# A change to a kernel

A Trainium2 kernel in raw Bass. Each change is traced through the code before it is run; then its result is given, and at the end why.

## The inputs

From the reference program:

~~~python
kernel_name = 'mk_cond_seq_d2_seqx_r8_5b48ae'
~~~

The reference program's inputs, by name, type and shape:

~~~text
x: float32 [32, 128, 128]
cond_1024: float32 [32, 128]
mask_BxSxSx11_ik0: int32 [32, 128, 128, 11]
L0_cond_W_mod: float32 [128, 768]
L0_cond_b_mod: float32 [768]
L0_cond_W_qkv: float32 [128, 3072]
L0_cond_W_out: float32 [1024, 128]
L0_cond_b_out: float32 [128]
L0_cond_W1: float32 [128, 512]
L0_cond_b1: float32 [512]
L0_cond_W2: float32 [512, 128]
L0_cond_b2: float32 [128]
L1_cond_W_self: float32 [128, 256]
L1_cond_b_self: float32 [128]
L1_cond_w_bias: float32 [11]
L1_cond_b_bias: float32 []
L1_cond_Wq: float32 [2, 128, 128]
L1_cond_bq: float32 [2, 128]
L1_cond_Wk: float32 [2, 128, 128]
L1_cond_bk: float32 [2, 128]
L1_cond_Wout: float32 [2, 16, 8, 128]
L1_cond_bout: float32 [2, 128]
~~~

## The kernel

This version passes the check below. Parts that the changes do not touch are left out, as marked.

~~~python
import numpy as np
import concourse.bass as bass
from concourse import mybir
from contextlib import ExitStack
B, T, D = 32, 128, 128
PAIRS = B // 2
HEADS, DH = 16, 64
INNER = HEADS * DH
CHUNKS = INNER // 128
MLP = 512
MCH = MLP // 128
EPS = 1e-5
QSCALE = DH ** -0.5
NG = 20
L = 11
GH, GD = 16, 8
# ... lines 17 to 19 left out
BM = 2 * NG
# ... lines 21 to 29 left out
class Programs:
    def __init__(self, sync=None, gpsimd=None, tensor=None, scalar=None, vector=None, **parts):
        self.sync, self.gpsimd, self.tensor, self.scalar, self.vector = sync, gpsimd, tensor, scalar, vector
        self.parts = parts
class Step:
    def __init__(self, half, par):
        self.half, self.par, self.n = half, par, half * 2 + par
def zero_wait(eng, s, value):
    if not isinstance(value, int) or value > 0:
        eng.wait_ge(s, value)
KEPT = 12
def setup_phase(nc, g, a, ctx):
    def sb(name, shape, dt=F32):
        return ctx.enter_context(nc.sbuf_tensor(name, shape, dt))
    def sem(name):
        return ctx.enter_context(nc.semaphore(name))
# ... lines 46 to 54 left out
    rows = sb("rows_sb", [B, 128])
# ... lines 56 to 108 left out
    def gpsimd(pool):
        pool.memset(g.ident[:], 0.0).then_inc(ident_steps, 1)
        pool.wait_ge(ident_steps, 1)
        pool.affine_select(out=g.ident[:], in_=g.ident[:], compare_op=ALU.not_equal, fill=1.0, base=0,
                           pattern=[[-1, 128]], channel_multiplier=1).then_inc(ident_steps, 1)
# ... lines 114 to 116 left out
    def store_rows(pool):
        pool.wait_ge(g.row_steps, 1)
        pool.dma_start(g.rows_d, rows[:]).then_inc(rows_stored, 16)
# ... lines 120 to 132 left out
    def cast_w1(act):
        act.wait_ge(w1_loaded, 16)
        act.activation(g.w1_hi[:], w1_raw[:], ACT.Copy).then_inc(hi_ready, 1)
    def make_silu(dve):
# ... lines 137 to 141 left out
        dve.tensor_tensor(siluT[:], siluT[:], cT[:], ALU.mult).then_inc(silu_steps, 1)
# ... lines 143 to 155 left out
    def save_rows(dve):
# ... lines 157 to 159 left out
        dve.tensor_scalar(g.modT[:, :, 7], g.modT[:, :, 6], b_outT[:], None, ALU.mult).then_inc(g.gate_cols_made, 1)
        dve.wait_ge(rows_ready, 1)
        dve.tensor_copy(rows[:], row_ps).then_inc(g.row_steps, 1)
    def split(dve, k):
# ... lines 164 to 166 left out
        dve.scalar_tensor_tensor(out=g.wq_lo[:, cols], in0=w_raw[:, cols],
                                 scalar=QSCALE if n < 2 else 1.0,
                                 in1=g.wq_hi[:, cols].bitcast(F32),
                                 op0=ALU.mult, op1=ALU.subtract).then_inc(g.part_split[k], 1)
# ... lines 171 to 189 left out
    def wait_high(pe, steps):
        pe.wait_ge(hi_ready, steps)
    def wait_columns(pe, count):
        pe.wait_ge(cols_saved, count)
    return Programs(sync=sync, gpsimd=gpsimd, tensor=tensor, scalar=scalar, store_rows=store_rows, wait_rows=wait_rows,
# ... lines 195 to 200 left out
def edge_phase(nc, g, ctx):
    def sem(name):
        return ctx.enter_context(nc.semaphore(name))
# ... lines 204 to 216 left out
    MAIN = 16
# ... lines 218 to 220 left out
        at = bass.ds(i * TS, TS) if not isinstance(i, int) else slice(i * TS, i * TS + TS)
        return g.sums[:, which].rearrange("p (j t) -> p j t", j=CELLS // TS)[:, :, at]
    def load(sp, i):
        toks = bass.ds(i * TS, TS) if not isinstance(i, int) else slice(i * TS, i * TS + TS)
        sp.dma_start(raw[:, 0:BM, :].rearrange("p r l -> p (r l)"),
                     adj_p[i][:, :, 0:NG, :].rearrange("b t m l -> t b (m l)")).then_inc(cells_loaded, 16)
        for c in range(ROWCH):
            dst = raw[:, BM + c * TS:BM + c * TS + TS, :].rearrange("p t l -> p (t l)")
            rows = g.adj[8 * c:8 * c + 8, 0:MAIN, toks, :] if c < 4 else g.adj[:, MAIN:NG, toks, :]
            sp.dma_start(dst, rows.rearrange("b m t l -> b m (t l)")).then_inc(cells_loaded, 16)
    def cast(act, i):
        act.wait_ge(cells_loaded, i * (16 * LOADS) + 16 * LOADS)
        zero_wait(act, labels_summed, i)
        act.activation(val, raw, ACT.Copy).then_inc(cells_cast, 1)
# ... lines 235 to 237 left out
    def weigh(pool, i):
        pool.wait_ge(cells_summed, i + 1)
        pool.tensor_tensor(val, val, g.w_bias[:].unsqueeze(1).broadcast_to([128, CELLS, L]),
                           ALU.mult).then_inc(cells_weighted, 1)
# ... lines 242 to 252 left out
    def make_bias(dve):
        first = slice(0, PAIRS * BM)
        dve.tensor_scalar(off, g.sums[:, 0, first], 0.0, NEG, ALU.is_le, ALU.mult).then_inc(off_made, 1)
# ... lines 256 to 268 left out
        for src, at in from_rows(g.bank[0]):
# ... lines 270 to 273 left out
        for src, at in from_rows(g.bank[1]):
# ... lines 275 to 278 left out
    return Programs(load=load, wait_raw_free=wait_raw_free, cast=cast, sum_cells=sum_cells, weigh=weigh, sum_labels=sum_labels,
                    turn_sums=turn_sums, make_bias=make_bias,
                    make_turned_bias=make_turned_bias)
def attention_phase(nc, g, ctx, setup, ffn, graph, edges):
    def sb(name, shape, dt=F32):
        return ctx.enter_context(nc.sbuf_tensor(name, shape, dt))
    def sem(name):
        return ctx.enter_context(nc.semaphore(name))
# ... lines 287 to 339 left out
        bank = bank_of(s, name)
# ... lines 341 to 343 left out
        before = sum(1 for n in range(-1, s.n) for use in uses(n) if counted(use))
# ... lines 345 to 372 left out
    def wait_empty(eng, s, name):
        mine = 0 if name in ("xt0", "xt", "fed") else 1
        zero_wait(eng, bank_free[bank_of(s, name)], count_to(s, name, True) - mine)
# ... lines 376 to 386 left out
        at = bass.ds(s.n * 2, 2) if not isinstance(s.n, int) else slice(2 * s.n, 2 * s.n + 2)
# ... lines 388 to 403 left out
    def sync(sp):
        def body(s):
# ... lines 406 to 408 left out
            if at(s, PAIRS - 2):
                sp.wait_ge(x1_stored, (PAIRS - 3) * 16)
# ... lines 411 to 416 stand in the diff
                load_residual(sp, s)
            if more(s, 1):
# ... lines 419 to 437 left out
    def gpsimd(pool):
# ... lines 439 to 443 left out
        def normalise(s, half, b):
            pool.wait_ge(rsum_ready, unit_of(s, half, b) + 1)
            p = p_of(half, b)
            for grp in range(2):
                heads = slice(4 * grp, 4 * grp + 4)
                pool.tensor_tensor(p[:, heads, :], p[:, heads, :],
                                   p_rsum[:, b, heads].unsqueeze(2).broadcast_to([128, 4, T]),
                                   ALU.mult).then_inc(p_ready, 1)
        def body(s):
# ... lines 453 to 459 left out
            if at(s, PAIRS - 2):
                fed = ffn.parts["pool_steps"](pool)
                fed.set_constants()
# ... lines 463 to 466 left out
        setup.gpsimd(pool)
        pool.memset(ln_const[:, 0], EPS).then_inc(ln_const_set, 1)
# ... lines 469 to 475 stand in the diff
        def last_body():
            fed = ffn.parts["pool_steps"](pool)
# ... lines 478 to 487 left out
    def tensor(pe):
# ... lines 489 to 495 left out
        def project_qk(s, name, parts=(None, None)):
# ... lines 497 to 524 left out
        def scores(s, half, b):
# ... lines 526 to 528 left out
            zero_wait(pe, exp_done, unit_of(s, half, b) * 8 - 8)
            for j in range(4):
                for e in range(2):
                    rows = slice(64 * e, 64 * e + 64)
# ... lines 533 to 690 left out
        half, b = int(name[1]), "ab".index(name[2])
        return v[:, b, half * 512:half * 512 + 512]
    def scalar(act):
        def save(s, name):
            wait_full(act, s, name)
            bank = bank_of(s, name)
            act.activation(qk_dst(name) if name[0] == "q" else v_dst(name), work_ps[bank],
                           ACT.Copy).then_inc(bank_free[bank], 1)
        def save_turned(s, half, b):
# ... lines 700 to 702 left out
            act.activation(pT[b][:, 4:8, :].rearrange("p m t -> p (m t)"), work_ps[bank],
                           ACT.Copy).then_inc(bank_free[bank], 1)
        def exps(s, half, b, first, count):
# ... lines 706 to 708 left out
            for m in range(first, first + count):
                j, e = m // 2, m % 2
                act.activation(p[:, m, :], s_ps[b][:, e, j, :], ACT.Exp,
                               bias=neg_max[:, b, 4 * e + j:4 * e + j + 1],
                               accum_out=p_sum[:, b, m:m + 1]).then_inc(exp_done, 1)
        def body(s):
# ... lines 715 to 731 left out
            if at(s, 0):
                act.wait_ge(g.kept_loaded, KEPT * 16)
                act.activation(g.w_out_hi[:], g.w_out_raw, ACT.Copy).then_inc(w_out_high, 1)
# ... lines 735 to 749 left out
        def last_body():
# ... lines 751 to 767 left out
            for b in range(2):
                at_step, name = weighted_at(LAST, 1, b)
                wait_full(act, at_step, name)
                act.activation(oT_hi[:, 4:8, b, :],
                               work_ps[bank_of(at_step, name)].rearrange("p (c t) -> p c t", c=4),
                               ACT.Copy).then_inc(oT_high, 1)
# ... lines 774 to 789 left out
    def vector(dve):
# ... lines 791 to 799 left out
        def ln_apply(s):
            dve.wait_ge(ln_rstd_made, s.n + 1)
            for b in range(2):
                dve.tensor_scalar(xhat[:, b, :], x_in[:, b, :], meanvar[:, b, 0:1], rstd[:, b:b + 1],
                                  ALU.subtract, ALU.mult).then_inc(xhat_ready, 1)
# ... lines 805 to 868 left out
        def save_v(s, name):
            wait_full(dve, s, name)
            bank = bank_of(s, name)
            dve.tensor_copy(v_dst(name), work_ps[bank]).then_inc(bank_free[bank], 1)
        def body(s):
            prev, nxt, second = step_from(s, -1), step_from(s, 1), step_from(s, 2)
# ... lines 875 to 886 left out
            if more(s, 2):
                ln_moments(second)
                wait_moments(second)
# ... lines 890 to 966 left out
        part = setup.parts
# ... lines 968 to 977 left out
        part["wait_first_columns"](dve)
# ... lines 979 to 1003 left out
    return Programs(sync=sync, gpsimd=gpsimd, tensor=tensor, scalar=scalar, vector=vector,
                    store_last_x1=store_last_x1)
def step_from(s, k):
    return Step(s.half + (s.par + k) // 2, (s.par + k) % 2)
def more(s, k):
    return not isinstance(s.n, int) or 0 <= s.n + k < PAIRS
def at(s, n):
    return isinstance(s.n, int) and s.n == n
def ffn_phase(nc, g, ctx, graph, edges):
    def sb(name, shape, dt=F32):
        return ctx.enter_context(nc.sbuf_tensor(name, shape, dt))
    def sem(name):
        return ctx.enter_context(nc.semaphore(name))
    def sems(name):
        return [sem(f"{name}{n}") for n in range(2)]
# ... lines 1019 to 1038 left out
    out_ps = [g.bank[3][:, 512 * n:512 * n + 2 * T] for n in range(2)]
    x_loaded, res_loaded = sems("f_x_loaded"), sems("f_res_loaded")
# ... lines 1041 to 1054 left out
    out_full = sem("f_out_full")
# ... lines 1056 to 1068 left out
    pair = lambda n: Step(n // 2, n % 2)
    def turn_ps(s):
        return second_turn_ps if at(s, 1) else next_turn_ps
    def sync(sp, store_last_x1=None, steps=False):
# ... lines 1073 to 1089 left out
        run_bodies(sp, body, start=1)
    def gpsimd(pool, steps=False):
# ... lines 1092 to 1101 left out
        def set_constants():
# ... lines 1103 to 1122 left out
        begin = graph.parts["pool_steps"](pool)
# ... lines 1124 to 1130 left out
    def tensor(pe, steps=False):
        def turn(s, dst):
            pe.wait_ge(xhat_ready, s.n * 2 + 2)
            zero_wait(pe, modulated, s.n)
# ... lines 1135 to 1148 left out
        def output(s):
            pe.wait_ge(gelu_done, s.n * 4 + 4)
            zero_wait(pe, gated, s.n - 1)
# ... lines 1152 to 1154 left out
            last.then_inc(out_full, 1)
        def turn_back(s):
            pe.wait_ge(gated, s.n + 1)
            zero_wait(pe, x2_ready, s.n)
            for b in range(2):
                last = pe.transpose(back_ps[:, b * D:b * D + D], gatedT[:, b, :], g.ident[:])
# ... lines 1161 to 1168 left out
        if steps:
# ... lines 1170 to 1174 left out
        begin = graph.parts["tensor_steps"](pe)
# ... lines 1176 to 1183 left out
        edges.parts["turn_sums"](pe, 0)
        pe.wait_ge(gelu_done, PAIRS * 4)
        edges.parts["turn_sums"](pe, 1)
# ... lines 1187 to 1192 stand in the diff
        begin.affinity(pair(0), 0)
        begin.self_features(pair(1))
        output(pair(PAIRS - 1))
        begin.wait_keys(1)
        turn_back(pair(PAIRS - 2))
        begin.turn_self(pair(1))
        begin.turn_x(pair(2))
        turn_back(pair(PAIRS - 1))
# ... lines 1201 to 1206 stand in the diff
        act.activation(table_seen[:], g.b1T[:, 0:1], func).then_inc(inc, 1)
    def scalar(act, steps=False):
        def gelu(s, first):
            act.wait_ge(hid_full, s.n * 2 + (first // 2 + 1))
            for c in range(first, first + 2):
                act.activation(hT[:, s.par, c, :], hid_ps[s.par][:, c, :], ACT.Gelu,
                               bias=g.b1T[:, c:c + 1]).then_inc(gelu_done, 1)
        def modulate(s):
            act.wait_ge(mod_cols_ready, s.n + 1)
            act.wait_ge(turned, s.n + 1)
            zero_wait(act, xT_split, s.n * 2)
            for b in range(2):
                last = act.activation(xT[:, b, :], turn_ps(s)[:, b * T:b * T + T], ACT.Identity,
                                      scale=mod_cols[:, s.par, b, 3:4], bias=mod_cols[:, s.par, b, 2:3])
            last.then_inc(modulated, 1)
        def gate(s):
            act.wait_ge(gate_cols_ready, s.n + 1)
            act.wait_ge(out_full, s.n + 1)
            zero_wait(act, turned_back, s.n)
            for b in range(2):
                last = act.activation(gatedT[:, b, :], out_ps[s.par][:, b * T:b * T + T], ACT.Identity,
                                      scale=gate_cols[:, s.par, b, 4:5], bias=gate_cols[:, s.par, b, 5:6])
            last.then_inc(gated, 1)
        def body(s):
# ... lines 1231 to 1234 left out
            if at(s, PAIRS - 2):
                begin.save_xT(pair(0))
            gate(step_from(s, -1))
        if steps:
# ... lines 1239 to 1241 left out
        begin = graph.parts["scalar_steps"](act)
        run_bodies(act, body, stop=PAIRS - 1)
        gelu(pair(PAIRS - 1), 0)
        gelu(pair(PAIRS - 1), 2)
        begin.save_selfT(pair(0))
# ... lines 1247 to 1253 stand in the diff
        gate(pair(PAIRS - 1))
        begin.save_selfT(pair(1))
        begin.weights(pair(0), 0)
# ... lines 1257 to 1263 stand in the diff
            for b in range(2):
                dve.bn_stats(stats[:, b, :], x_in[:, s.par, b, :]).then_inc(stats_made, 1)
            dve.wait_ge(stats_made, s.n * 2 + 2)
# ... lines 1267 to 1269 left out
        def normalise(s):
            dve.wait_ge(rstd_made, s.n + 1)
            for b in range(2):
                dve.tensor_scalar(xhat[:, b, :], x_in[:, s.par, b, :], meanvar[:, b, 0:1], rstd[:, b:b + 1],
                                  ALU.subtract, ALU.mult).then_inc(xhat_ready, 1)
# ... lines 1275 to 1277 left out
        def split(s):
            flat = xT[:].rearrange("p b t -> p (b t)")
            dve.wait_ge(modulated, s.n + 1)
            zero_wait(dve, hid_full, s.n * 2)
# ... lines 1282 to 1284 left out
        def residual(s):
            flat = lambda t: t[:, s.par].rearrange("p b f -> p (b f)")
            dve.wait_ge(res_loaded[s.par], s.half * 16 + 16)
            zero_wait(dve, x2_stored[s.par], s.half * 16)
# ... lines 1289 to 1333 left out
        begin = graph.parts["vector_steps"](dve)
# ... lines 1335 to 1352 left out
    return Programs(sync=sync, gpsimd=gpsimd, tensor=tensor, scalar=scalar, vector=vector,
                    sync_steps=lambda sp: sync(sp, steps=True), pool_steps=lambda pool: gpsimd(pool, True),
# ... lines 1355 to 1357 left out
def graph_phase(nc, g, ctx, edges):
    def sb(name, shape, dt=F32):
        return ctx.enter_context(nc.sbuf_tensor(name, shape, dt))
    def sem(name):
        return ctx.enter_context(nc.semaphore(name))
    def sems(name):
        return [sem(f"{name}{n}") for n in range(2)]
    HC = 128 // NG
    KC = HC * NG
# ... lines 1367 to 1372 stand in the diff
    q_row = sb("g_q_row", [128, 2, 2, D])
    self_nat = sb("g_self", [128, 2, 2, D])
    self_b = sb("g_self_b", [128, 2, 2, D])
    b_gsum = sb("g_b_sum", [128, D])
    xT = sb("g_xT", [128, 2 * T])
    selfT = sb("g_selfT", [128, 2, T])
# ... lines 1379 to 1389 stand in the diff
    r_sum = sb("g_r_sum", [128, 2, 2, GH])
    o = g.late_outputs[:].rearrange("p (s b d f) -> p s b d f", s=2, b=2, d=2)
    o_sum = sb("g_o_sum", [128, 2, D])
    y = sb("g_y", [128, 2, 2, D])
    aff_ps = [g.bank[n][:].rearrange("p (s c) -> p s c", s=2)[:, :, 0:HM]
              .rearrange("p s (d h m) -> p s d h m", d=2, h=GH // 2) for n in range(2)]
# ... lines 1396 to 1407 stand in the diff
    q_full, q_saved = sem("g_q_full"), sem("g_q_saved")
    k_full, k_saved = sem("g_k_full"), sem("g_k_saved")
    v_full, v_saved = sem("g_v_full"), sem("g_v_saved")
# ... lines 1411 to 1415 left out
    shifted = sem("g_shifted")
    exp_done = sem("g_exp_done")
    wT_full = sems("g_wT_full")
    wT_saved = sems("g_wT_saved")
    out_full = sem("g_out_full")
    r_sum_ready = sem("g_r_sum_ready")
    o_ready = sem("g_o_ready")
    o_added = sem("g_o_added")
    y_ready = sem("g_y_ready")
    last_steps = sem("g_last_steps")
# ... lines 1426 to 1432 stand in the diff
        with eng.Fori(2, PAIRS // 2 - 2) as r:
            body(Step(r, 0))
            body(Step(r, 1))
        for n in range(PAIRS - 4, PAIRS + 1):
# ... lines 1437 to 1475 stand in the diff
                         g.rows_p[s.n].partition_broadcast(128)).then_inc(q_row_loaded[s.par], 16)
        def load_res(s):
# ... lines 1478 to 1486 left out
        def body(s):
# ... lines 1488 to 1490 left out
                load(step_from(s, 4))
            if more(s, -1):
# ... lines 1493 to 1498 stand in the diff
        for n in range(2):
            load_res(Step(0, n))
# ... lines 1501 to 1509 left out
    def gpsimd(pool, steps=False):
        def block_keys(s, b):
            if b == 0:
                pool.wait_ge(k_saved, s.n + 1)
            pool.tensor_tensor(k_block[:, s.par, b], g.blockmask[:].rearrange("p (h m) -> p h m", h=HALF).unsqueeze(1)
                               .broadcast_to([128, 2, HALF, NG]),
                               kT[:, :, b, :].unsqueeze(2).broadcast_to([128, 2, HALF, NG]),
                               ALU.mult).then_inc(k_block_ready, 1)
        def sum_outputs(s):
            pool.wait_ge(o_ready, unit_count(s, 1))
            zero_wait(pool, y_ready, s.n)
# ... lines 1521 to 1524 left out
        def finish(s):
            pool.wait_ge(rectified, s.n + 1)
            pool.wait_ge(res_loaded[s.par], s.half * 16 + 16)
            zero_wait(pool, y_stored[s.par], s.half * 16)
            pool.tensor_tensor(y[:, s.par], o_sum[:], x_res[:, s.par], ALU.add).then_inc(y_ready, 1)
        def add_output_bias(s):
            zero_wait(pool, o_added, s.n * 2 - 2)
            pool.wait_ge(self_saved, s.n + 1)
            pool.tensor_tensor(self_b[:, s.par], self_nat[:, s.par],
                               b_gsum[:].unsqueeze(1).broadcast_to([128, 2, D]), ALU.add).then_inc(self_b_ready, 1)
# ... lines 1535 to 1550 left out
    def tensor(pe, steps=False):
        def turn_x(s):
            pe.wait_ge(x_loaded[s.par], s.half * 16 + 16)
            zero_wait(pe, selfT_saved, s.n)
            if at(s, 1):
                pe.wait_ge(q_saved, 1)
            for b in range(2):
                last = pe.transpose(turns_ps[:, b * T:b * T + T], x_in[:, s.par, b, :], g.ident[:])
            last.then_inc(xT_full, 1)
        def self_features(s):
            pe.wait_ge(xT_saved, s.n + 1)
            zero_wait(pe, q_saved, s.n)
            for b in range(2):
                last = pe.matmul(turns_ps[:, b * D:b * D + D], xT[:, b * T:b * T + T], g.w_self[:, 0, :],
                                 start=True, stop=True)
            last.then_inc(self_full, 1)
        def turn_self(s):
            pe.wait_ge(self_saved, s.n + 1)
            for b in range(2):
                last = pe.transpose(turns_ps[:, b * T:b * T + T], self_nat[:, s.par, b, :], g.ident[:])
            last.then_inc(selfT_full, 1)
        def keys(s):
            pe.wait_ge(selfT_saved, s.n + 1)
            zero_wait(pe, wT_saved[0], unit_count(step_from(s, -2), 1))
            for d in range(2):
                last = pe.matmul(k_ps(s)[:, d * BM:d * BM + BM], g.gqk_w[:, 2 + d, :],
                                 selfT[:, :, 0:NG], start=True, stop=True)
            last.then_inc(k_full, 1)
        def queries(s):
            if more(s, 1) and not at(s, 0):
                pe.wait_ge(xT_saved, s.n + 2)
            for d in range(2):
# ... lines 1583 to 1598 stand in the diff
            pe.wait_ge(k_block_ready, unit_count(s, b))
            zero_wait(pe, shifted, unit_count(s, b) - 2)
            for d in range(2):
                for half in range(2):
                    rows = slice(64 * half, 64 * half + 64)
                    last = pe.matmul(aff_ps[b][:, half, d].rearrange("p h m -> p (h m)"), qT[rows, d, b, :],
                                     k_block[rows, s.par, b, d].rearrange("p h m -> p (h m)"), start=True, stop=True)
            last.then_inc(aff_full, 1)
        def turn_w(s, b):
            pe.wait_ge(exp_done, unit_count(s, b))
            if b == 0 and more(s, 1):
                pe.wait_ge(k_saved, s.n + 2)
            for d in range(2):
                zero_wait(pe, wT_saved[d], unit_count(s, b) - 1)
                flat = w[:, b, d].rearrange("p h m -> p (h m)")
                for c in range(GCH):
                    rows = min(KC, HM - c * KC)
                    last = pe.transpose(wT_ps[d][0:rows, c * T:c * T + T], flat[:, c * KC:c * KC + rows],
# ... lines 1617 to 1651 stand in the diff
                weights_v(s, 0)
            if second:
                turn_self(step_from(s, 2))
            if here:
                turn_w(s, 1)
            if at(s, PAIRS - 1):
# ... lines 1658 to 1676 stand in the diff
    def scalar(act, steps=False):
        def save_xT(s):
            act.wait_ge(xT_full, s.n + 1)
# ... lines 1680 to 1693 stand in the diff
                last = act.activation(qT[:, d].rearrange("p b t -> p (b t)"), turns_ps[:, d * 2 * T:d * 2 * T + 2 * T],
                                      ACT.Identity, bias=q_bias[:, d:d + 1], scale=GSCALE)
            last.then_inc(q_saved, 1)
        def save_k(s):
            zero_wait(act, k_block_ready, s.n * 2)
            act.wait_ge(k_full, s.n + 1)
            for d in range(2):
                last = act.activation(kT[:, d].rearrange("p b m -> p (b m)"), k_ps(s)[:, d * BM:d * BM + BM],
                                      ACT.Identity, bias=g.gqk_b[:, 2 + d:3 + d])
# ... lines 1703 to 1706 left out
        def weights(s, b):
            act.wait_ge(shifted, unit_count(s, b))
            flat = w[:, b].rearrange("p d h m -> p (d h m)")
            act.activation(flat, flat, ACT.Exp).then_inc(exp_done, 1)
        def save_wT(s, b):
            for d in range(2):
                act.wait_ge(wT_full[d], unit_count(s, b))
                full_rows = HM // KC
                act.activation(wT[:, d, 0:full_rows, :].rearrange("p c t -> p (c t)"),
                               wT_ps[d][0:KC, 0:full_rows * T], ACT.Copy)
                rest = HM - full_rows * KC
                act.activation(wT[0:rest, d, full_rows, :], wT_ps[d][0:rest, full_rows * T:GCH * T],
                               ACT.Copy).then_inc(wT_saved[d], 1)
        def body(s):
            here, nxt, second = more(s, 0), more(s, 1), more(s, 2)
            if here:
# ... lines 1723 to 1726 left out
            if second:
                save_selfT(step_from(s, 2))
            if here:
                save_wT(s, 1)
            if more(s, 3):
                save_xT(step_from(s, 3))
            if nxt:
                weights(step_from(s, 1), 0)
# ... lines 1735 to 1744 stand in the diff
        run_bodies(act, body)
    def vector(dve, steps=False):
# ... lines 1747 to 1749 left out
        def save_self(s):
            dve.wait_ge(g.rows_tested, s.n + 1)
            dve.wait_ge(q_row_loaded[s.par], s.half * 16 + 16)
            zero_wait(dve, self_b_ready, s.n - 1)
            dve.wait_ge(self_full, s.n + 1)
            for b in range(2):
                last = dve.scalar_tensor_tensor(out=self_nat[:, s.par, b, :], in0=q_row[:, s.par, b, :],
# ... lines 1757 to 1766 stand in the diff
                last = dve.tensor_tensor(aff_ps[b][:, half], aff_ps[b][:, half],
                                         g.sums[:, :, bias_at(s, b)].unsqueeze(2)
                                         .broadcast_to([128, 2, HALF, NG]), ALU.add)
# ... lines 1770 to 1772 left out
        def row_max(s, b):
            dve.wait_ge(biased, unit_count(s, b))
            dve.reduce_max(by_head(w_max[:, b]), by_half(aff_ps[b]), AX.X).then_inc(max_ready, 1)
        def shift_scores(s, b):
            dve.wait_ge(max_ready, unit_count(s, b))
            dve.tensor_tensor(w[:, b].rearrange("p d (s h) m -> p s d (h m)", s=2),
                              aff_ps[b].rearrange("p s d h m -> p s d (h m)"),
                              w_max[:, b].unsqueeze(2).broadcast_to([128, 2 * GH, NG]),
                              ALU.subtract).then_inc(shifted, 1)
        def invert_sums(s, b):
            dve.wait_ge(out_full, unit_count(s, b))
            dve.reciprocal(r_sum[:, b], out_ps[:, :, :, GD]).then_inc(r_sum_ready, 1)
        def save_out(s, b):
            dve.wait_ge(r_sum_ready, unit_count(s, b))
            dve.tensor_tensor(o[:, s.par, b].rearrange("p d (h v) -> p d h v", h=GH), out_ps[:, :, :, 0:GD],
                              r_sum[:, b].unsqueeze(3).broadcast_to([128, 2, GH, GD]),
                              ALU.mult).then_inc(o_ready, 1)
        def finish_last(s, b):
            out = y[:, s.par, b]
            dve.wait_ge(o_ready, unit_count(s, b))
# ... lines 1793 to 1802 left out
        def body(s):
            here, nxt, second = more(s, 0), more(s, 1), more(s, 2)
            if here:
# ... lines 1806 to 1808 left out
                invert_sums(step_from(s, -1), 1)
                save_out(step_from(s, -1), 1)
# ... lines 1811 to 1820 stand in the diff
                invert_sums(s, 0)
                save_out(s, 0)
            if at(s, PAIRS - 1):
                finish_last(s, 0)
# ... lines 1825 to 1832 stand in the diff
            begin = Kept()
            begin.save_self, begin.add_bias, begin.row_max = save_self, add_bias, row_max
# ... lines 1835 to 1842 stand in the diff
    with ExitStack() as ctx:
        def sb(name, shape, dt=F32):
            return ctx.enter_context(nc.sbuf_tensor(name, shape, dt))
        g = Kept()
        g.rows_d = nc.dram_tensor("rows_scratch", (B, D), F32, kind="Internal").ap()
        x1_d = nc.dram_tensor("x1_scratch", (B, T, D), F32, kind="Internal").ap()
        x2_d = nc.dram_tensor("x2_scratch", (B, T, D), F32, kind="Internal").ap()
# ... lines 1850 to 1858 left out
        g.w_out_hi = sb("w_out_hi", [128, CHUNKS, D], F32R)
        g.w_out_lo = sb("w_out_lo", [128, CHUNKS, D], F32R)
        g.gate_cols_made = ctx.enter_context(nc.semaphore("gate_cols_made"))
        g.late_blocks = sb("late_blocks", [128, 2 * 2 * 2 * GH * NG])
        g.late_weights = sb("late_weights", [128, 2 * 2 * GH * NG])
        g.late_outputs = sb("late_outputs", [128, 2 * 2 * 2 * GH * GD])
# ... lines 1865 to 1868 left out
        g.w2 = sb("w2_sb", [128, MCH, D])
        g.w_self = sb("w_self_sb", [128, 2, D])
        g.b_selfT = sb("b_selfT_sb", [128, 1])
        g.nonzero = sb("nonzero_rows", [128, B])
        g.rows_summed = ctx.enter_context(nc.semaphore("rows_summed"))
        g.rows_tested = ctx.enter_context(nc.semaphore("rows_tested"))
# ... lines 1875 to 1881 stand in the diff
        g.blockmask = sb("blockmask", [128, GH // 2 * NG])
        g.kept_loaded = ctx.enter_context(nc.semaphore("kept_loaded"))
# ... lines 1884 to 1889 left out
        g.sums = sb("edge_sums", [128, 2, PAIRS * BM + ROWCH * T])
        g.edges_made = ctx.enter_context(nc.semaphore("edges_made"))
        g.wide = sb("wide", [128, CHUNKS * 2 * 2 * T])
        g.bank = [ctx.enter_context(nc.psum_tensor(f"banks{n}", [128, 1024], F32)) for n in range(4)]
        setup = setup_phase(nc, g, a, ctx)
        edges = edge_phase(nc, g, ctx)
        graph = graph_phase(nc, g, ctx, edges)
        ffn = ffn_phase(nc, g, ctx, graph, edges)
        attention = attention_phase(nc, g, ctx, setup, ffn, graph, edges)
        with nc.Block() as block:
            @block.sync
            def _(sp):
                attention.sync(sp)
                ffn.sync(sp, attention.parts["store_last_x1"])
                graph.sync(sp)
# ... lines 1905 to 1915 left out
            def _(act):
                attention.scalar(act)
                ffn.scalar(act)
                graph.scalar(act)
            @block.vector
            def _(dve):
                attention.vector(dve)
                ffn.vector(dve)
                graph.vector(dve)
def kernel(**inputs):
    import numpy as _np
# ... lines 1927 to 1930 left out
    t = {k: _np.asarray(v) for k, v in inputs.items()}
    gqk = _np.stack([t["L1_cond_Wq"][0], t["L1_cond_Wq"][1], t["L1_cond_Wk"][0], t["L1_cond_Wk"][1]])
    gb = _np.stack([t["L1_cond_bq"][0], t["L1_cond_bq"][1], t["L1_cond_bk"][0], t["L1_cond_bk"][1]])
    laid = {
        "x": t["x"], "cT": t["cond_1024"].T, "mask": t["mask_BxSxSx11_ik0"],
        "w_mod": t["L0_cond_W_mod"], "b_mod": t["L0_cond_b_mod"],
        "b_modT": t["L0_cond_b_mod"].reshape(6, D).T,
        "w_qkv": t["L0_cond_W_qkv"], "w_out": t["L0_cond_W_out"], "b_out": t["L0_cond_b_out"],
        "w1": t["L0_cond_W1"], "b1T": t["L0_cond_b1"].reshape(MCH, 128).T,
        "w2": t["L0_cond_W2"], "b2T": t["L0_cond_b2"].reshape(D, 1),
# ... lines 1941 to 1947 stand in the diff
    arrays, a = {}, {}
    for name, value in laid.items():
        value = _np.ascontiguousarray(value)
        arrays[f"in_{name}"] = value
        ap = nc.dram_tensor(f"in_{name}", value.shape, _mybir.dt.from_np(value.dtype), kind="ExternalInput").ap()
        a[name] = ap
    a["out"] = nc.dram_tensor("out_0", (B, T, D), F32, kind="ExternalOutput").ap()
# ... lines 1955 to 1957 left out
~~~

## The check

Each version is built for the chip and then run in the instruction-level simulator with its race detector on. The run must end, and the outputs must be finite and agree with the reference within bounds. A version can fail by a data race, a semaphore race, a deadlock, NaN or inf, wrong values, a read of memory that it has not written, or a refusal by the build. The simulator fills memory that was never written with NaN and refuses most reads of bytes that still belong to an earlier tile.

## Change 1, to the kernel above

~~~diff
--- before.py
+++ after.py
@@ -411,6 +411,7 @@
                 fed = ffn.parts["sync_steps"](sp)
                 fed.load(F0)
                 fed.load(F1)
+                graph.parts["clear_images"](sp)
             if more(s, -1):
                 wait_free(sp, s, "out")
                 sp.dma_start(g.x1_p[s.n - 1], x1[:]).then_inc(x1_stored, 16)
@@ -469,7 +470,6 @@
         pool.memset(ln_const[:, 1], -0.5).then_inc(ln_const_set, 1)
         pool.wait_ge(ln_const_set, 2)
         rstd_of(FIRST)
-        graph.parts["mask_values"](pool)
         normalise(FIRST, 0, 0)
         rstd_of(Step(0, 1))
         setup.parts["store_rows"](pool)
@@ -1187,6 +1187,7 @@
         pe.wait_ge(x2_ready, PAIRS - 2)
         begin.keys(pair(0))
         begin.queries(pair(0))
+        begin.values(pair(0))
         output(pair(PAIRS - 2))
         begin.turn_x(pair(1))
         pe.wait_ge(g.edges_made, 2)
@@ -1201,6 +1202,7 @@
         begin.affinity(pair(0), 1)
         begin.keys(pair(1))
         begin.queries(pair(1))
+        begin.values(pair(1))
         pe.wait_ge(x2_ready, PAIRS)
     def load_table(act, func, inc):
         act.wait_ge(g.kept_loaded, KEPT * 16)
@@ -1247,7 +1249,7 @@
         begin.save_k(pair(0))
         begin.wait_constants()
         begin.save_q(pair(0))
-        begin.copy_keys(pair(0))
+        begin.save_v(pair(0))
         gate(pair(PAIRS - 2))
         begin.save_xT(pair(1))
         load_table(act, ACT.Exp, tables_loaded)
@@ -1257,7 +1259,7 @@
         begin.save_xT(pair(2))
         begin.save_k(pair(1))
         begin.save_q(pair(1))
-        begin.copy_keys(pair(1))
+        begin.save_v(pair(1))
     def vector(dve, steps=False):
         def moments(s):
             dve.wait_ge(x_loaded[s.par], s.half * 16 + 16)
@@ -1367,6 +1369,7 @@
     GCH = -(-GH // HC)
     HM = GH * NG
     GW = GD + 1
+    VW = 2 * GCH * GW
     FILL = 5
     x_in = sb("g_x_in", [128, 2, 2, D])
     x_res = sb("g_x_res", [128, 2, 2, D])
@@ -1379,11 +1382,10 @@
     q_bias = sb("g_q_bias", [128, 2])
     qT = sb("g_qT", [128, 2, 2, T])
     kT = sb("g_kT", [128, 2, 2, NG])
-    kvT6 = sb("g_kvT6", [128, 2, 2, HC, NG])
     HALF = GH // 2
     k_block = g.late_blocks[:, 0:8 * HALF * NG].rearrange("p (s b d h m) -> p s b d h m", s=2, b=2, d=2, h=HALF)
-    v_mask = sb("g_v_mask", [KC, GH, GD])
-    v_block = sb("g_v_block", [KC, 2, 2, 2, GH, GW])
+    v_rows = sb("g_v_rows", [BM, HC, 2, GCH, GW])
+    v_block = sb("g_v_block", [KC, 2, 2, HC, 2, GCH, GW])
     w = g.late_weights[:].rearrange("p (b d h m) -> p b d h m", b=2, d=2, h=GH)
     w_max = sb("g_w_max", [128, 2, 2 * GH])
     wT = sb("g_wT", [KC, 2, GCH, T])
@@ -1396,12 +1398,15 @@
     wT_ps = [g.bank[3][:, 0:GCH * T], g.bank[2][:, 512:512 + GCH * T]]
     first_k_ps, next_k_ps = g.bank[2][:, 768:768 + 2 * BM], g.bank[3][:, GCH * T:GCH * T + 2 * BM]
     turns_ps = g.bank[2][:, 0:512]
-    vo_ps = g.bank[3][:, 512:1024]
-    out_ps = vo_ps[:, 0:2 * GH * GW].rearrange("p (d h v) -> p d h v", d=2, h=GH)
+    out_ps = g.bank[3][:, 512:512 + 2 * GH * GW].rearrange("p (d h v) -> p d h v", d=2, h=GH)
+    VC = HC * GCH * GD
+    v_ps = [bank[0:BM, at:at + VC] for bank, at in ((g.bank[3], 512 + 2 * GH * GW), (g.bank[0], 832))]
     x_loaded, res_loaded, q_row_loaded = sems("g_x_loaded"), sems("g_res_loaded"), sems("g_q_row_loaded")
     y_stored = sems("g_y_stored")
     self_b_ready = sem("g_self_b_ready")
-    kv6_ready = sem("g_kv6_ready")
+    v_image_cleared = sem("g_v_image_cleared")
+    v_stored, v_loaded = sems("g_v_stored"), sems("g_v_loaded")
+    v_cleared = sem("g_v_cleared")
     xT_full, xT_saved = sem("g_xT_full"), sem("g_xT_saved")
     self_full, self_saved = sem("g_self_full"), sem("g_self_saved")
     selfT_full, selfT_saved = sem("g_selfT_full"), sem("g_selfT_saved")
@@ -1426,7 +1431,6 @@
     last_ready = sem("g_last_ready")
     rectified = sem("g_rectified")
     consts_set = sem("g_consts_set")
-    mask_steps = sem("g_mask_steps")
     def run_bodies(eng, body):
         for n in range(4):
             body(Step(n // 2, n % 2))
@@ -1437,39 +1441,46 @@
             body(Step(n // 2, n % 2))
     def k_ps(s):
         return first_k_ps if at(s, 0) else next_k_ps
-    def values_at(s, b):
-        bank = (g.bank[0], turns_ps)[b] if at(s, PAIRS - 1) else vo_ps
-        return bank[0:KC, 0:2 * GH * GD].rearrange("p (d h v) -> p d h v", d=2, h=GH)
     def unit_count(s, b):
         return s.n * 2 + (b + 1)
     def bias_at(s, b):
         at = s.n * BM + b * NG
         return slice(at, at + NG) if isinstance(s.n, int) else bass.ds(at, NG)
-    def mask_values(pool):
-        pool.memset(v_mask[:], 1.0).then_inc(mask_steps, 1)
-        pool.wait_ge(mask_steps, 1)
-        steps = 1
-        for c in range(GCH):
-            heads = min(HC, GH - c * HC)
-            part = v_mask[:, c * HC:c * HC + heads, :]
-            for base, mult, step_h in ((0, 1, -NG), (NG - 1, -1, NG)):
-                pool.affine_select(out=part, in_=part, compare_op=ALU.is_ge, fill=0.0, base=base,
-                                   pattern=[[step_h, heads], [0, GD]], channel_multiplier=mult
-                                   ).then_inc(mask_steps, 1)
-                steps += 1
-                pool.wait_ge(mask_steps, steps)
+    ROW = HC * VW
+    DIAGONAL = NG * ROW + VW
+    v_image = nc.dram_tensor("v_image", (2, 2, HC * DIAGONAL), F32, kind="Internal").ap()
+    def v_whole(n):
+        return v_image[n][:, 0:KC * ROW].rearrange("b (p e) -> p b e", e=ROW)
+    def v_diagonal(n, b):
+        blocks = v_image[n, b].rearrange("(s x) -> s x", x=DIAGONAL)[:, 0:NG * ROW]
+        return blocks.rearrange("s (m e) -> m s e", e=ROW)[:, :, 0:VW]
     def set_constants(dve):
         dve.wait_ge(g.kept_loaded, KEPT * 16)
-        dve.wait_ge(mask_steps, 1 + 2 * GCH)
-        for n in range(2):
-            for b in range(2):
-                dve.tensor_copy(v_block[:, n, b, :, :, GD],
-                                v_mask[:, :, 0].unsqueeze(1).broadcast_to([KC, 2, GH]))
+        dve.memset(v_rows[:], 1.0)
+        dve.memset(v_block[:], 0.0).then_inc(v_cleared, 1)
         dve.tensor_scalar(q_bias[:], g.gqk_b[:, 0:2], GSCALE, None, ALU.mult)
         dve.tensor_tensor(b_gsum[:], g.b_gout[:, 0:D], g.b_gout[:, D:2 * D], ALU.add).then_inc(b_gouts_added, 1)
         dve.wait_ge(b_gouts_added, 1)
         dve.tensor_tensor(b_gsum[:], b_gsum[:], g.b_self[:], ALU.add).then_inc(consts_set, 1)
+    def clear_images(sp):
+        sp.wait_ge(v_cleared, 1)
+        for n in range(2):
+            sp.dma_start(v_whole(n),
+                         v_block[:, n].rearrange("p b s d c v -> p b (s d c v)")).then_inc(v_image_cleared, 16)
     def sync(sp):
+        def move_values(s):
+            if at(s, 0):
+                sp.wait_ge(v_image_cleared, 2 * 16)
+            zero_wait(sp, v_loaded[s.par], s.half * 16)
+            sp.wait_ge(v_saved, s.n * 2 + 2)
+            for b in range(2):
+                sp.dma_start(v_diagonal(s.par, b),
+                             v_rows[b * NG:b * NG + NG].rearrange("p s d c v -> p s (d c v)")
+                             ).then_inc(v_stored[s.par], 16)
+            sp.wait_ge(v_stored[s.par], s.half * 32 + 32)
+            zero_wait(sp, out_full, unit_count(step_from(s, -2), 1))
+            sp.dma_start(v_block[:, s.par].rearrange("p b s d c v -> p b (s d c v)"),
+                         v_whole(s.par)).then_inc(v_loaded[s.par], 16)
         def load(s):
             sp.dma_start(x_in[:, s.par], g.x2_p[s.n]).then_inc(x_loaded[s.par], 16)
             sp.dma_start(q_row[:, s.par],
@@ -1493,6 +1504,8 @@
                 store(step_from(s, -1))
                 if more(s, 1):
                     load_res(step_from(s, 1))
+            if more(s, 2):
+                move_values(step_from(s, 2))
         for n in range(2):
             sp.wait_ge(g.x2_stored[n], 16)
             load(Step(0, n))
@@ -1583,16 +1596,11 @@
                 last = pe.matmul(turns_ps[:, d * 2 * T:d * 2 * T + 2 * T], g.gqk_w[:, d, :],
                                  selfT[:].rearrange("p b t -> p (b t)"), start=True, stop=True)
             last.then_inc(q_full, 1)
-        def values(s, b):
-            pe.wait_ge(kv6_ready, s.n + 1)
-            if at(s, PAIRS - 1) and b == 1:
-                pe.wait_ge(q_saved, PAIRS)
-            elif at(s, PAIRS - 1):
-                pe.wait_ge(shifted, unit_count(s, 0))
-            else:
-                zero_wait(pe, o_ready, unit_count(s, b) - 1)
-            pe.matmul(values_at(s, b).rearrange("p d h v -> p (d h v)"), kvT6[:, s.par, b].rearrange("p h m -> p (h m)"),
-                      g.gout_w[:].rearrange("p d v -> p (d v)"), start=True, stop=True).then_inc(v_full, 1)
+        def values(s):
+            zero_wait(pe, v_saved, s.n * 2)
+            for d in range(2):
+                last = pe.matmul(v_ps[d], selfT[:, :, 0:NG], g.gout_w[:, d, :], start=True, stop=True)
+            last.then_inc(v_full, 1)
         def affinity(s, b):
             if b == 0:
                 pe.wait_ge(q_saved, s.n + 1)
@@ -1617,35 +1625,28 @@
                                         g.ident[:])
                 last.then_inc(wT_full[d], 1)
         def weights_v(s, b):
-            pe.wait_ge(v_saved, unit_count(s, b))
-            if at(s, PAIRS - 1):
-                pe.wait_ge(o_ready, unit_count(s, b) - 1)
+            if b == 0:
+                pe.wait_ge(v_loaded[s.par], s.half * 16 + 16)
+            zero_wait(pe, o_ready, unit_count(s, b) - 1)
             for d in range(2):
                 pe.wait_ge(wT_saved[d], unit_count(s, b))
                 for c in range(GCH):
                     rows = min(KC, HM - c * KC)
                     heads = slice(c * HC, c * HC + rows // NG)
-                    last = pe.matmul(out_ps[:, d, heads, :].rearrange("p h v -> p (h v)"),
-                                     wT[0:rows, d, c, :],
-                                     v_block[0:rows, s.par, b, d, heads, :].rearrange("p h v -> p (h v)"),
-                                     start=True, stop=True)
+                    last = pe.matmul(out_ps[:, d, heads, :], wT[0:rows, d, c, :],
+                                     v_block[0:rows, s.par, b, 0:rows // NG, d, c, :], start=True, stop=True)
             last.then_inc(out_full, 1)
         def multiply_identity():
             for n in range(FILL):
                 pe.matmul(g.bank[0][:, 512:640], g.ident[:], g.ident[:], start=True, stop=True)
         def body(s):
             here, nxt, second = more(s, 0), more(s, 1), more(s, 2)
-            if at(s, PAIRS - 1):
-                values(s, 0)
-                values(s, 1)
             if here:
                 turn_w(s, 0)
             if at(s, PAIRS - 1):
                 multiply_identity()
             if second:
                 self_features(step_from(s, 2))
-            if here and not at(s, PAIRS - 1):
-                values(s, 0)
             if nxt:
                 affinity(step_from(s, 1), 0)
             if here:
@@ -1658,19 +1659,18 @@
                 multiply_identity()
             if more(s, 3):
                 turn_x(step_from(s, 3))
-            if here and not at(s, PAIRS - 1):
-                values(s, 1)
             if nxt:
                 affinity(step_from(s, 1), 1)
             if second:
                 keys(step_from(s, 2))
                 queries(step_from(s, 2))
+                values(step_from(s, 2))
             if here:
                 weights_v(s, 1)
         if steps:
             begin = Kept()
             begin.turn_x, begin.self_features, begin.turn_self = turn_x, self_features, turn_self
-            begin.keys, begin.queries, begin.affinity = keys, queries, affinity
+            begin.keys, begin.queries, begin.values, begin.affinity = keys, queries, values, affinity
             begin.wait_keys = lambda count: pe.wait_ge(k_saved, count)
             return begin
         run_bodies(pe, body)
@@ -1680,14 +1680,15 @@
             act.activation(xT[:], turns_ps[:, 0:2 * T], ACT.Copy).then_inc(xT_saved, 1)
         def save_selfT(s):
             act.wait_ge(selfT_full, s.n + 1)
-            zero_wait(act, kv6_ready, s.n)
             act.activation(selfT[:].rearrange("p b t -> p (b t)"), turns_ps[:, 0:2 * T], ACT.Identity,
                            bias=g.b_selfT[:]).then_inc(selfT_saved, 1)
-        def copy_keys(s):
-            act.wait_ge(selfT_saved, s.n + 1)
-            zero_wait(act, v_full, unit_count(step_from(s, -2), 1))
-            act.activation(kvT6[:, s.par], selfT[:, :, 0:NG].unsqueeze(2).broadcast_to([128, 2, HC, NG]),
-                           ACT.Copy).then_inc(kv6_ready, 1)
+        def save_v(s):
+            act.wait_ge(v_full, s.n + 1)
+            for n in range(2):
+                zero_wait(act, v_stored[n], (s.half + (1 if n < s.par else 0)) * 32)
+            for d in range(2):
+                act.activation(v_rows[:, :, d, :, 0:GD], v_ps[d].rearrange("p (s c v) -> p s c v", s=HC, c=GCH),
+                               ACT.Copy).then_inc(v_saved, 1)
         def save_q(s):
             act.wait_ge(q_full, s.n + 1)
             for d in range(2):
@@ -1735,10 +1736,10 @@
             if second:
                 save_k(step_from(s, 2))
                 save_q(step_from(s, 2))
-                copy_keys(step_from(s, 2))
+                save_v(step_from(s, 2))
         if steps:
             begin = Kept()
-            begin.save_xT, begin.save_selfT, begin.copy_keys = save_xT, save_selfT, copy_keys
+            begin.save_xT, begin.save_selfT, begin.save_v = save_xT, save_selfT, save_v
             begin.save_k, begin.save_q, begin.weights = save_k, save_q, weights
             begin.wait_constants = lambda: act.wait_ge(consts_set, 1)
             return begin
@@ -1757,10 +1758,6 @@
                                                 scalar=nonzero_row(s, b), in1=turns_ps[:, b * D:b * D + D],
                                                 op0=ALU.mult, op1=ALU.add)
             last.then_inc(self_saved, 1)
-        def save_v(s, b):
-            dve.wait_ge(v_full, unit_count(s, b))
-            dve.tensor_tensor(v_block[:, s.par, b, :, :, 0:GD], values_at(s, b),
-                              v_mask[:].unsqueeze(1).broadcast_to([KC, 2, GH, GD]), ALU.mult).then_inc(v_saved, 1)
         def add_bias(s, b):
             dve.wait_ge(aff_full, unit_count(s, b))
             for half in range(2):
@@ -1811,10 +1808,7 @@
             if at(s, PAIRS):
                 finish_last(step_from(s, -1), 1)
             if here:
-                save_v(s, 0)
                 shift_scores(s, 1)
-            if at(s, PAIRS - 1):
-                save_v(s, 1)
             if second:
                 save_self(step_from(s, 2))
             if here:
@@ -1825,8 +1819,6 @@
             if nxt:
                 add_bias(step_from(s, 1), 0)
                 row_max(step_from(s, 1), 0)
-            if here and not at(s, PAIRS - 1):
-                save_v(s, 1)
             if nxt:
                 shift_scores(step_from(s, 1), 0)
         if steps:
@@ -1835,8 +1827,8 @@
             begin.shift_scores = shift_scores
             return begin
         run_bodies(dve, body)
-    return Programs(sync=sync, gpsimd=gpsimd, tensor=tensor, scalar=scalar, vector=vector, mask_values=mask_values,
-                    set_constants=set_constants,
+    return Programs(sync=sync, gpsimd=gpsimd, tensor=tensor, scalar=scalar, vector=vector,
+                    clear_images=clear_images, set_constants=set_constants,
                     pool_steps=lambda pool: gpsimd(pool, True), tensor_steps=lambda pe: tensor(pe, True),
                     scalar_steps=lambda act: scalar(act, True), vector_steps=lambda dve: vector(dve, True))
 def build(nc, a):
@@ -1875,7 +1867,7 @@
         g.b_self = sb("b_self_sb", [128, D])
         g.gqk_w = sb("gqk_w", [128, 4, D])
         g.gqk_b = sb("gqk_b", [128, 4])
-        g.gout_w = sb("gout_w", [128, 2, GH * GD])
+        g.gout_w = sb("gout_w", [128, 2, 18 * GD])
         g.b_gout = sb("b_gout_sb", [128, 2 * D])
         g.w_bias = sb("w_bias_sb", [128, L])
         g.b_bias = sb("b_bias_sb", [128, 1])
@@ -1941,7 +1933,8 @@
         "w_selfT": t["L1_cond_W_self"].T, "b_self": t["L1_cond_b_self"],
         "w_bias": t["L1_cond_w_bias"], "b_bias": t["L1_cond_b_bias"].reshape(1),
         "gqkT": gqk.transpose(2, 0, 1), "gbT": gb.T,
-        "w_goutT": t["L1_cond_Wout"].transpose(3, 0, 1, 2).reshape(D, 2, GH * GD),
+        "w_goutT": _np.pad(t["L1_cond_Wout"].transpose(3, 0, 1, 2), ((0, 0), (0, 0), (0, 2), (0, 0)))
+        .reshape(D, 2, 3, 6, GD).transpose(0, 1, 3, 2, 4).reshape(D, 2, 18 * GD),
         "b_gout": t["L1_cond_bout"].reshape(2 * D),
         "blockmask": _np.kron(_np.tile(_np.eye(GH // 2), (2, 1)), _np.ones((GD, NG))).astype(_np.float32),
     }
~~~

### Trace

1. Hunks in order.
- Attention sync: `clear_images(sp)` is added at pair PAIRS-2. Attention gpsimd: `mask_values` is removed.
- FFN tensor: `values(pair(0))` and `values(pair(1))` are added after the queries. FFN scalar: `copy_keys` becomes `save_v`.
- Graph buffers: `kvT6` and `v_mask` go. `v_rows` [40,6,2,3,9] and `v_block` [120,2,2,6,2,3,9] come in.
- PSUM: `out_ps` stays at bank[3] 512:800. `v_ps` is bank[3] 800:944 and bank[0] 832:976.
- Semaphores: `kv6_ready` and `mask_steps` go. `v_image_cleared`, `v_stored`, `v_loaded` and `v_cleared` come in.
- DRAM `v_image`, `clear_images`, `move_values`, the new `values`, `save_v`, operands of `weights_v`, body orders, and `gout_w` padded to 18 heads.

2. Do the image indices hold? HC=6, KC=120, GCH=3, VW=54, ROW=324, DIAGONAL=20*324+54=6534. Image length is 6*6534=39204, and `v_whole` takes 120*324=38880. `v_diagonal` element (m,s,e) sits at s*6534+m*324+e = (20s+m)*324+54s+e, which is row 20s+m, block s. The last written element ends at 5*6534+19*324+54=38880, inside bounds. The source `v_rows[b*NG:...]` is [20,6,54] and matches.

3. Do the heads agree? `laid` puts head 6c+s at (s,c,v). `values` gives 144 columns in that order, and `save_v` reads `(s c v)`. In `weights_v`, chunk c has partition 20s+m and right operand `[0:rows, ..., 0:rows // NG, d, c, :]`, so output head c*6+s. For c=2 there are 80 rows and heads 12 to 15. The padding heads are not read. Each `out_ps` element gets one matmul with start=True. Values are right, and the constant column is the 1.0 left by `dve.memset(v_rows[:], 1.0)`.

4. Are all bytes written before reading? `v_rows` and `v_block` are memset in `set_constants`. ACT meets `wait_constants` before `save_v(pair(0))`. SP meets `v_cleared` before the clear, and `v_image_cleared` >= 32 before the first diagonal store. All that `v_whole` takes is then defined.

5. Counts on SP. `v_stored[par]` gains 32 per pair and is awaited at half*32+32. `v_loaded[par]` gains 16. `save_v` for pair 3 (half 1, par 1) waits `v_stored[0]` >= 64 and `v_stored[1]` >= 32, so pair 2 and pair 1 are stored. Pair 2 waits 32 and 32. `v_saved` gains 2 per pair and is awaited at 2n+2. Each DMA group is awaited at its full total, as the Trainium skill's DMA page requires.

6. Is there a cycle? `move_values(s+2)` waits for `out_full` of (s,1). PE body s needs `v_loaded` of s, moved two bodies earlier. `turn_x(s+3)` needs a load SP issued before that. No cycle appears. Who moves pairs 0 and 1? `run_bodies` starts at 0, and the sync lines after `load_res(Step(0, n))` are left out. They are unchanged and may call `body` with negative steps, which `more` supports, so this stays open. The place where `set_constants` is called is also left out.

7. WAR on `selfT` with the `kv6_ready` wait gone: `values(s)` reads it on PE before `turn_self(s+1)`, and `save_selfT` waits for `selfT_full`. MATMULs complete in program order by the Trainium skill's TensorE page, so this closes.

8. SBUF per partition: removed 1920+512+4608=7040 bytes; added 1296+5184+128=6608. It shrinks. Engine operands: ACT reads PSUM and writes 40 partitions with three free dims, which is legal.

9. PSUM banks. g.bank[3] 512:1024 is one 2 KiB bank and holds both `out_ps` and `v_ps[0]`. The Trainium skill's PSUM page says two engines on one bank and quadrant at once collide even at disjoint columns. Is `values(s+2)` ordered after the DVE reads of `out_ps` for (s,0)? Middle trip s=5: PE issues `weights_v(5,0)`, `turn_self(7)`, `turn_w(5,1)`, `turn_x(8)`, `affinity(6,1)`, `keys(7)`, `queries(7)`, `values(7)`, `weights_v(5,1)`. DVE runs `shift_scores(5,1)`, `save_self(7)`, `invert_sums(5,0)`, `save_out(5,0)`. PE's waits reach `shifted` of (5,1) and `self_saved` of 7, both before `invert_sums(5,0)`. `values(7)` waits only `v_saved` >= 14, from `save_v(6)`. The wait on `o_ready` for (5,0) stands in `weights_v(5,1)`, after `values(7)`. Nothing printed orders them.

10. Reverse direction: is `weights_v(5,1)` ordered after ACT's `save_v(7)` reads of `v_ps[0]`? Its waits are `o_ready` >= 11 and `wT_saved` >= 12. ACT reaches `save_v(7)` after `save_wT(5,1)`, `weights(6,0)`, `save_k(7)` and `save_q(7)`. No `v_saved` wait remains in `weights_v`. PE writes the bank while ACT may read it.

11. g.bank[0] 512:1024 holds half of `aff_ps[0]` (512:832) and `v_ps[1]`. `affinity(6,0)` fills it in body 5, and DVE's `add_bias(6,0)`, `row_max` and `shift_scores` read it at the end of body 5. `values(7)` writes 832:976 with no wait on `shifted` for (6,0). At the handover, `affinity(0,0)` waits `q_saved` >= 1, which ACT raises before `save_v(pair(0))`, so that pair is open too.

12. Does other sharing in the code carry a guard? `keys` writes bank[3] 384:464 beside `wT_ps[0]` at 0:384 and waits `wT_saved[0]`. `turn_w` waits `k_saved`. Those columns are disjoint from the `wT_ps[0]` columns, so the waits serve the bank. The new accesses have no such wait.

13. Weighing. Indices, values, counts and space close. The missing orders of steps 9 to 11 recur on most pairs. By bytes nothing overlaps, so a detector that compares only bytes would let it run. The hidden start of the sync loop is a smaller open matter. The forecast is a PSUM bank conflict, met first at the handover: `affinity(pair(0), 0)` against `save_v(pair(0))`, or `values(pair(0))` against reads of the turned sums in bank[0].

Verdict before the run: it fails with a data race (chance of passing: 42 in 100).

### Result

The version was refused by the build.

~~~text
AssertionError: matmul: the stationary operand (lhsT) lowers to [[256, 128], [128, 2], [1, 20]], which must be a [K, M] pattern with exactly one free dimension (got 3 dims including the partition dim); slice or rearrange lhsT so its free dims merge (the compiler back end: "RHS AP can only have one free dimension")
  line 1902, in build: @block.tensor
  line 1905, in _: ffn.tensor(pe)
  line 1190, in tensor: begin.values(pair(0))
  line 1602, in values: last = pe.matmul(v_ps[d], selfT[:, :, 0:NG], g.gout_w[:, d, :], start=True, stop=True)
~~~

## Trying a fix

The message refuses the stationary operand of `pe.matmul(v_ps[d], selfT[:, :, 0:NG], ...)`, added by the change in `values`. `selfT` is [128, 2, T] with T = 128, so a partition row holds 256 elements. Cutting each half to NG = 20 leaves [256, 128], [128, 2], [1, 20]: the step of 128 between the halves is not 20, so the two free dims cannot merge. `keys` uses the same slice as its moving operand, which the rule does not concern. The old `values` passed packed `kvT6`. A repair can supply 40 adjacent columns in (b m) order. Two matmuls, one per b, would put the second output at partition 20, which is not a column tile start. A packed copy made beside `selfT` keeps `v_rows`, the image and all counts. The stationary operand in `weights_v` has one free dim already.

~~~diff
--- before.py
+++ after.py
@@ -1380,4 +1380,5 @@
     xT = sb("g_xT", [128, 2 * T])
     selfT = sb("g_selfT", [128, 2, T])
+    keysT = sb("g_keysT", [128, BM])
     q_bias = sb("g_q_bias", [128, 2])
     qT = sb("g_qT", [128, 2, 2, T])
@@ -1600,5 +1601,5 @@
             zero_wait(pe, v_saved, s.n * 2)
             for d in range(2):
-                last = pe.matmul(v_ps[d], selfT[:, :, 0:NG], g.gout_w[:, d, :], start=True, stop=True)
+                last = pe.matmul(v_ps[d], keysT[:], g.gout_w[:, d, :], start=True, stop=True)
             last.then_inc(v_full, 1)
         def affinity(s, b):
@@ -1681,4 +1682,7 @@
         def save_selfT(s):
             act.wait_ge(selfT_full, s.n + 1)
+            act.activation(keysT[:].rearrange("p (b m) -> p b m", b=2),
+                           turns_ps[:, 0:2 * T].rearrange("p (b t) -> p b t", b=2)[:, :, 0:NG],
+                           ACT.Identity, bias=g.b_selfT[:])
             act.activation(selfT[:].rearrange("p b t -> p (b t)"), turns_ps[:, 0:2 * T], ACT.Identity,
                            bias=g.b_selfT[:]).then_inc(selfT_saved, 1)
~~~

`keysT` lowers to one free dim of 40. ACT writes it before the activation that raises `selfT_saved`, on which `keys` waits ahead of `values`; the next write waits for `selfT_full`, raised after `values` on PE. It costs 160 bytes per partition, less than the change freed. The bank orders that steps 9 to 11 found missing remain, and the build stopped before any of them could be tested. The hidden call of `set_constants` could also leave `v_cleared` late. Those weigh heavily. Chance of passing: 50 in 100.

The patched version failed with a data race.

~~~text
PsumBankConflict: PSUM bank conflict (core 0): PE WRITE(banks0) and the earlier DVE READ(banks0) both use PSUM bank 1, partitions 0-31, and nothing orders them: the earlier instruction is DVE instruction #861 and engine PE is only synchronized with DVE instructions through #856. Two engines may not access one 2048-byte PSUM bank within the same 32-partition quadrant at the same time, reads included and whether or not their bytes overlap (here partitions 0-127 on DVE and 0-39 on PE): the bank is one single-ported RAM per partition and the hardware does not arbitrate. On trn2 the NEFF runs to completion and NRT reports TRAINIUM_NC_ERROR_TYPE_PSUM_COLLISION (NRT_EXEC_COMPLETED_WITH_ERR, code 1004), a colliding read can return corrupted data and a colliding Activation or DVE write is mostly dropped; measured for every pairing of a PE write, an Activation read or write and a DVE read or write in one block, clean across quadrants and across banks. Order the two with a semaphore wait, or put them on different banks. (neuron-cc's scheduler fences such pairs, in a pass concourse does not run;
~~~

### A second try, on top of the first

The first fault is gone: the build passes `values`, and a second fault that it hid shows. PE writes partitions 0-39 of `banks0`, bank 1, which is `v_ps[1]` at columns 832:976, the only 40-partition output there. DVE instruction #861 reads the same bank over 0-127: the half of `aff_ps[0]` at 512:832. PE is synchronized only through #856, because `values` adds no wait on DVE. This is step 11 in kind; steps 9 and 10 name the same slip for `v_ps[0]` beside `out_ps`. The message is cut after its neuron-cc remark. Waits in the shared banks would have to go both ways. `turns_ps` already passes through a chain of owners, so both outputs fit there at 0:288 once `q_saved` is reached, and its next writer has to wait for `v_saved`.

~~~diff
--- before.py
+++ after.py
@@ -1402,5 +1402,5 @@
     out_ps = g.bank[3][:, 512:512 + 2 * GH * GW].rearrange("p (d h v) -> p d h v", d=2, h=GH)
     VC = HC * GCH * GD
-    v_ps = [bank[0:BM, at:at + VC] for bank, at in ((g.bank[3], 512 + 2 * GH * GW), (g.bank[0], 832))]
+    v_ps = [turns_ps[0:BM, d * VC:d * VC + VC] for d in range(2)]
     x_loaded, res_loaded, q_row_loaded = sems("g_x_loaded"), sems("g_res_loaded"), sems("g_q_row_loaded")
     y_stored = sems("g_y_stored")
@@ -1568,5 +1568,5 @@
             zero_wait(pe, selfT_saved, s.n)
             if at(s, 1):
-                pe.wait_ge(q_saved, 1)
+                pe.wait_ge(v_saved, 2)
             for b in range(2):
                 last = pe.transpose(turns_ps[:, b * T:b * T + T], x_in[:, s.par, b, :], g.ident[:])
@@ -1574,5 +1574,5 @@
         def self_features(s):
             pe.wait_ge(xT_saved, s.n + 1)
-            zero_wait(pe, q_saved, s.n)
+            zero_wait(pe, v_saved, s.n * 2)
             for b in range(2):
                 last = pe.matmul(turns_ps[:, b * D:b * D + D], xT[:, b * T:b * T + T], g.w_self[:, 0, :],
@@ -1599,5 +1599,5 @@
             last.then_inc(q_full, 1)
         def values(s):
-            zero_wait(pe, v_saved, s.n * 2)
+            pe.wait_ge(q_saved, s.n + 1)
             for d in range(2):
                 last = pe.matmul(v_ps[d], keysT[:], g.gout_w[:, d, :], start=True, stop=True)
~~~

`values` now follows ACT's reads in `save_q`. `turn_x(pair(1))` and every later `self_features` follow `save_v`, whose two increments per pair give the counts 2 and `s.n * 2`. Banks of `out_ps` and `aff_ps` no longer see `values`. The new waits add a path from `v_stored` through `save_v` to PE; SP stores the earlier pair without needing that PE step, so no printed cycle forms. The hidden moves of pairs 0 and 1 remain the main risk. Chance of passing: 77 in 100.

The patched version passed the check.

The run confirms that the stationary operand builds and that no bank conflict remains under the check; it was not run on a chip. The second try says that #861 reads "the half of `aff_ps[0]`". The message names only `banks0`, bank 1, so this guesses: `make_turned_bias` reads `g.bank[0]` too, in lines partly left out. Moving `v_ps` covers both. The patch cures both faults, but `self_features` now waits for `save_v`.

## Why change 1 failed

The rule comes from the message: lhsT must be a `[K, M]` pattern with exactly one free dimension. The old `values` kept it with `kvT6[:, s.par, b].rearrange("p h m -> p (h m)")`, a contiguous run of 120.

The second rule is that two engines on one PSUM bank and quadrant need an order even where their bytes are disjoint. In the old code `values` used `vo_ps`, whose columns overlap `out_ps`, and its wait on `o_ready` put it after the DVE reads of that bank. At the last pair it waited for `shifted` before it wrote `g.bank[0]`. The change removed these waits from `values` along with the old placement, and put the new outputs beside `out_ps` and `aff_ps[0]`. A wait on `o_ready` now stands in `weights_v`; the one for (s,0) comes after `values(s+2)` and does not order it.

On a chip. The build refuses this version, so no program exists and nothing reaches a chip.

The trace in hindsight. No step tested the stationary operand. Step 3 read `values` for its column order and step 9 for its waits; the legality check at the end of step 8 covered only ACT. Taking `selfT[:, :, 0:NG]` as a legal lhsT was the unchecked assumption, and the removed code kept a separate flattened copy, `kvT6`. The verdict of a data race therefore named the wrong failure for this version, which the build refused before any access could race.

The race was real all the same, and showed once the build passed. The run after the first try bears out step 13 in kind: a bank conflict in `g.bank[0]`, with `values` as the writer and DVE as the reader. That fits its second candidate, the reads of the turned sums. It does not fit the first candidate, since `save_v` runs on ACT. The orders that steps 9 and 10 found missing in `g.bank[3]` were never tested alone, because the patched version moves both outputs to `turns_ps`.

To carry over. When a change moves a sliced tile into the stationary position of a matmul, write out its steps and counts and check that the free dims merge into one. A slice that builds as the moving operand does not show that it is legal as lhsT. When an output moves to another PSUM bank, check its order against every other engine that uses that bank in the same quadrants, in both directions.
